# A change to a kernel

A Trainium2 kernel in raw Bass. Each change is traced through the code before it is run; then its result is given, and at the end why.

## The inputs

From the reference program:

~~~python
kernel_name = 'mk_adaln_d1_jaxref_r8_1cfd9a'
~~~

The reference program's inputs, by name, type and shape:

~~~text
L0_attn_x: float32 [4, 1024, 128]
L0_attn_Wq: float32 [128, 128]
L0_attn_bq: float32 [128]
L0_attn_Wk: float32 [128, 128]
L0_attn_bk: float32 [128]
L0_attn_Wv: float32 [128, 128]
L0_attn_bv: float32 [128]
L0_attn_Wo: float32 [128, 128]
L0_attn_bo: float32 [128]
L0_ffn_W1: float32 [8, 128, 512]
L0_ffn_b1: float32 [8, 512]
L0_ffn_W2: float32 [8, 512, 128]
L0_ffn_b2: float32 [8, 128]
L0_ffn_gate_w: float32 [128, 8]
L0_ffn_gate_b: float32 [8]
L0_ffn_temperature: float32 []
L0_c: float32 [4, 128]
L0_wmod: float32 [128, 768]
~~~

## The kernel

This version passes the check below. Parts that the changes do not touch are left out, as marked.

~~~python
from contextlib import ExitStack
import concourse.bass as bass
import numpy as np
from concourse import mybir
def adaln_block(nc, x_d, wq_d, bq_d, wk_d, bk_d, wv_d, bv_d, wo_d, bo_d,
                w1_d, b1_d, w2_d, b2_d, gw_d, gb_d, temp_d, c_d, wmod_d, out_d):
    F32, BF16, U32, F32R = mybir.dt.float32, mybir.dt.bfloat16, mybir.dt.uint32, mybir.dt.float32r
    ALU, ACT, AX = mybir.AluOpType, mybir.ActivationFunctionType, mybir.AxisListType
    ds = bass.ds
    P = 128
    B, S, D = x_d.shape
    E, _, F = w1_d.shape
    H, DK = 16, D // 16
    MOD = 6
    G = 512
    GT = G // P
    KG = S // G
    NG = B * KG
    QT = S // P
    FC = F // P
    SLOTS = 8
    ITERS = B * H // SLOTS
    QUAD = 4
    NPART = 3
    PAIRS = 6
    ROWS = PAIRS * DK
    SHIFT = 2 * ROWS
    NT = B * QT
    KROWS = SHIFT + NPART
    LAG = 3
    HW = 16
    OUTS = B * H // 2
    RING = 4
    PV, MISC = 6, 7
    W_LOADS = 13
    SCALE = 1.0 / float(np.sqrt(DK))
    EPS = 1e-5
    ctx = ExitStack()
    with ctx:
        def sb(name, shape, dt=F32):
            return ctx.enter_context(nc.sbuf_tensor(name, shape, dt))
        def sem(name):
            return ctx.enter_context(nc.semaphore(name))
        x_sb = sb("x_sb", [P, NG, GT, D])
        w1 = sb("w1", [P, 2, E, F], F32R)
        w2 = sb("w2", [P, 2, E, FC * D], F32R)
        wT = sb("wT", [P, 4, D])
        ident = sb("ident", [P, P])
        ident_b = sb("ident_b", [P, P], BF16)
        cT = sb("cT", [P, B])
        silu_t = sb("silu_t", [P, 2, B])
        siluT = sb("siluT", [P, B])
        mod_c = sb("mod_c", [P, MOD, B])
        gaB = sb("gaB", [P, B, D])
        gaboB = sb("gaboB", [P, B, D])
        gbiasB = sb("gbiasB", [P, E])
        tempB = sb("tempB", [P, 1])
        rtemp = sb("rtemp", [P, 1])
        b1c = sb("b1c", [P, E * FC])
        bq = sb("bq", [P, 1])
        bk = sb("bk", [P, 1])
        gate_w = sb("gate_w", [P, E])
        mhalf = sb("mhalf", [P, NT])
        to_rows = sb("to_rows", [P, 2, 2 * HW])
        stats = sb("stats", [P, NT, 6])
        mean = sb("mean", [P, NT])
        var = sb("var", [P, 4, NT])
        vareps = sb("vareps", [P, NT])
        rstd = sb("rstd", [P, NT])
        xn = sb("xn", [P, KG, GT, D])
        hT = sb("hT", [P, KG, G])
        qf = sb("qf", [P, KG, G])
        kf = sb("kf", [P, KG, G])
        o_st = qf
        oT = kf
        y_sb = xn
        iota_e = sb("iota_e", [P, E])
        b2c = sb("b2c", [P, E])
        gb_c = sb("gb_c", [P, 3, B])
        def placed_in(stack):
            return lambda name, shape, dt=F32: stack.enter_context(nc.sbuf_tensor(name, shape, dt))
        with ExitStack() as attention_phase:
            sa = placed_in(attention_phase)
            o_all = sa("o_all", [P, OUTS, GT, KG, 2 * DK])
            v_all = sa("v_all", [P, B * H * QT * DK])
            q_stack = sa("q_stack", [P, SLOTS, S], BF16)
            k_stack = sa("k_stack", [P, SLOTS // 2, S], BF16)
            v_stage = sa("v_stage", [P, SLOTS, QT, 32])
            rsum = sa("rsum", [P, 2, 4 * QT // 2])
            nmax = sa("nmax", [P, SLOTS, QT])
            nmax_r = sa("nmax_r", [P, SLOTS, 2, QT])
            nmax_p = sa("nmax_p", [P, SLOTS, NPART, QT], BF16)
            nmaxT = sa("nmaxT", [NPART * QT, SLOTS, P], BF16)
            with ExitStack() as start_phase:
                ss = placed_in(start_phase)
                w_raw = ss("w_raw", [P, 4, D])
                wmod = ss("wmod", [P, MOD * D])
                silu_b = ss("silu_b", [P, B, P])
                gate_t = ss("gate_t", [P, 2, B, D])
                q_parts = ss("q_parts", [P, KG, NPART, G], BF16)
                k_parts = ss("k_parts", [P, KG, NPART, G], BF16)
                bvB = ss("bvB", [P, D])
                boB = ss("boB", [P, D])
                b2_raw = ss("b2_raw", [E, D])
                b1_raw = ss("b1_raw", [E * FC, P])
            probs = sa("probs", [P, RING, S])
            w12_raw = sa("w12_raw", [P, 2, F])
            pv_sb = sa("pv_sb", [P, 2, G])
        with ExitStack() as ffn_phase:
            sf = placed_in(ffn_phase)
# ... lines 111 to 121 left out
            with ExitStack() as routing_phase:
                sr = placed_in(routing_phase)
                w_parts = sr("w_parts", [P, NT, NPART, E], BF16)
                w_rest = sr("w_rest", [P, 2, NT, E])
                hot = sr("hot", [P, 2, NG * GT, E])
# ... lines 127 to 131 left out
        psum = ctx.enter_context(nc.psum_tensor("psum", [P, 8 * 512], F32))
        def bank(n, k=1):
            return psum[:, n * 512:(n + k) * 512]
        q_dram = nc.dram_tensor("q_dram", (B * H, DK, PAIRS, S), BF16, kind="Internal").ap()
        k_dram = nc.dram_tensor("k_dram", (B * H, DK, PAIRS, S), BF16, kind="Internal").ap()
# ... lines 137 to 149 left out
        shift_loaded = [sem(f"shift_loaded{s}") for s in range(SLOTS)]
        st_ready, exp_done, mx_ready, mx_free, k_chain, nmax_split, nmaxT_ready, nmaxT_evac = (
            sem(n) for n in ("st_ready", "exp_done", "mx_ready", "mx_free", "k_chain", "nmax_split", "nmaxT_ready", "nmaxT_evac"))
        pv_done, pv_evac, oT_ready, rsum_ready, o_done, v_staged = (
            sem(n) for n in ("pv_done", "pv_evac", "oT_ready", "rsum_ready", "o_done", "v_staged"))
        o_staged, xg_ready, ao_ready, ao_evac, y_mm, y_scaled, x2_ready = (
            sem(n) for n in ("o_staged", "xg_ready", "ao_ready", "ao_evac", "y_mm", "y_scaled", "x2_ready"))
# ... lines 157 to 168 left out
        def wait_apart(eng, semaphore, value):
            eng.wait_ge(semaphore, value)
            eng.sem_inc(waits_apart, 1)
# ... lines 172 to 175 left out
        def _(sp):
            sp.sem_inc(out_stored, 16)
            for k in range(KG):
                sp.sem_inc(q_written[k], NPART * 16)
                sp.sem_inc(k_written[k], NPART * 16)
            sp.dma_start(x_sb[:, :, :, :], x_v.rearrange("g p t d -> p g (t d)")).then_inc(x_loaded, 16)
            sp.dma_start(cT[:, :], c_d.rearrange("b d -> d b"), allow_slow_non_contiguous=True).then_inc(small_loaded, 16)
# ... lines 183 to 193 left out
            with sp.Fori(0, B) as b:
                for k in range(KG):
                    for split, dram, written, copies in (
                            (q_split, q_dram, q_written, [(0, q_parts[:, k, :, :]), (3, q_parts[:, k, 0:2, :]),
                                                          (5, q_parts[:, k, 0:1, :])]),
                            (k_split, k_dram, k_written, [(at, k_parts[:, k, n:n + 1, :].broadcast_to([P, NPART - n, G]))
                                                          for n, at in enumerate((0, 3, 5))])):
                        sp.wait_ge(split, 2 + b * KG + k + 1)
# ... lines 202 to 204 left out
            for k in range(KG):
                sp.wait_ge(q_written[k], (B + 1) * NPART * 16)
                sp.wait_ge(k_written[k], (B + 1) * NPART * 16)
            def load_q(i, s):
                r = (s % 2) * ROWS
                src = q_dram[ds(i * SLOTS + s, 1), :, :, :].rearrange("a d n t -> (a d n) t")
                sp.dma_start(q_stack[r:r + ROWS, s, :], src).then_inc(q_loaded[s], 16)
            def load_k(i, s):
                src = k_dram[ds(i * SLOTS + s, 2), :, :, :].rearrange("a d n t -> (a d n) t")
                sp.dma_start(k_stack[0:SHIFT, s // 2, :], src).then_inc(k_loaded[s // 2], 16)
            def store_shift(m_count, s):
                sp.wait_ge(nmaxT_evac, 1 + m_count)
                sp.dma_start(q_stack[SHIFT:KROWS, s, :], nmaxT[:, s, :]).then_inc(shift_loaded[s], 16)
            sp.wait_ge(stacks_cleared, 3)
            for s in range(SLOTS):
                load_q(0, s)
                if s % 2 == 0:
                    load_k(0, s)
            for s in range(QUAD - 1):
                store_shift(s + 1, s)
            def attention(i, first=False, last=False):
                for s in range(SLOTS):
                    if s == 0:
                        for n, src in enumerate((w1_d[ds(i, 1), :, :].rearrange("e d f -> (e d) f"),
                                                 w2_d[ds(i, 1), :, :].rearrange("e (c f) d -> (e f) c d", f=P))):
                            dst = w12_raw[:, n, :]
                            sp.wait_ge(w_split, i + 1)
                            sp.dma_start(dst if n == 0 else dst.rearrange("p (c d) -> p c d", c=FC), src)\
                              .then_inc(w12_loaded, 16)
                    if not last or s <= QUAD:
                        store_shift(SLOTS * i + s + QUAD, (s + QUAD - 1) % SLOTS)
                    if not last:
                        sp.wait_ge(st_ready, SLOTS * 16 * i + 16 * (s + 1))
                        load_q(i + 1, s)
                        if s % 2:
                            load_k(i + 1, s - 1)
# ... lines 241 to 250 left out
        def _(pool):
# ... lines 252 to 255 left out
            def link(ins):
                chain[0] += 1
                ins.then_inc(pool_chain, 1)
                pool.wait_ge(pool_chain, chain[0])
# ... lines 260 to 280 left out
            def rstd_of(count):
                pool.wait_ge(var_ready, count)
                link(nc.gpsimd.tensor_scalar(vareps[:, :], var[:, 3, :], EPS, None, ALU.add))
                nc.gpsimd.tensor_tensor(rstd[:, :], vareps[:, :], mhalf[:, :], ALU.pow).then_inc(rstd_ready, 1)
            rstd_of(1)
            with pool.Fori(0, B) as b:
                for k in range(KG):
                    g = b * KG + k
                    pool.wait_ge(k_evac, 2 + g + 1)
                    pool.wait_ge(k_written[k], (b + 1) * NPART * 16)
                    part = [k_parts[:, k, n, :] for n in range(NPART)]
                    nc.gpsimd.tensor_tensor(kf[:, k, :], kf[:, k, :], part[0], ALU.subtract).then_inc(k_chain, 1)
                    wait_apart(pool, k_chain, g * 2 + 1)
# ... lines 294 to 296 left out
            def stage_v(i, quad, pv_count):
                wait_apart(pool, pv_done, pv_count)
                W = QUAD * QT * DK
                v_v = v_all[:, ds(i * 2 * W + quad * W, W)].rearrange("p (s a k d) -> p a s k d", a=2, k=QT, d=DK)
                for a in range(2):
                    ins = nc.gpsimd.tensor_copy(v_stage[:, quad * QUAD + a:(quad + 1) * QUAD:2, :, a * HW:a * HW + DK],
                                                v_v[:, a, :, :, :])
                ins.then_inc(v_staged, 1)
            def split_max(m, s):
                wait_apart(pool, mx_free, 2 + QT * (m + 1))
                r1, r2 = nmax_r[:, s, 0, :], nmax_r[:, s, 1, :]
                part = [nmax_p[:, s, n, :] for n in range(NPART)]
                nc.gpsimd.tensor_copy(part[0], nmax[:, s, :]).then_inc(sm_chain, 1)
                wait_apart(pool, sm_chain, 4 * m + 1)
# ... lines 311 to 318 left out
            stage_v(0, 0, RING)
            for m in range(QUAD):
                split_max(m, m)
            def attention(i, first=False, last=False):
                for s in range(SLOTS):
                    if s == 0:
                        stage_v(i, 1, RING + QT * SLOTS * i)
                    if not last or s < QUAD:
                        split_max(SLOTS * i + s + QUAD, (s + QUAD) % SLOTS)
                    if s == 2:
                        for t in range(GT):
                            xt = x_sb[:, ds(i, 1), t, :].rearrange("p a d -> p (a d)")
                            ins = nc.gpsimd.tensor_tensor(
                                xt, xt, gaboB[:, ds(i // KG, 1), :].rearrange("p a d -> p (a d)"), ALU.add)
                        ins.then_inc(xg_ready, 1)
                    if s == 5:
                        pool.wait_ge(w12_loaded, 32 * (i + 1))
                        for n, w in enumerate((w1, w2)):
                            high, low = (w[:, j, ds(i, 1), :].rearrange("p a f -> p (a f)") for j in range(2))
                            nc.gpsimd.tensor_copy(high, w12_raw[:, n, :]).then_inc(ws_chain, 1)
                            pool.wait_ge(ws_chain, 2 * i + n + 1)
                            ins = nc.gpsimd.tensor_tensor(low, w12_raw[:, n, :], high.bitcast(F32), ALU.subtract)
                        ins.then_inc(w_split, 1)
                    if s == QUAD and not last:
                        stage_v(i + 1, 0, RING + QT * (SLOTS * i + QUAD))
            attention(0, first=True)
            with pool.Fori(1, ITERS - 1) as i:
                attention(i)
            attention(ITERS - 1, last=True)
            HALF_OUTS = H // 2
            pool.wait_ge(o_done, 1 + OUTS)
            with pool.Fori(0, B) as b:
                for k in range(KG):
                    g = b * KG + k
                    wait_apart(pool, ao_ready, (b + 1) * KG)
                    for t in range(GT):
                        last = nc.gpsimd.tensor_copy(
                            o_st[:, k, t * D:(t + 1) * D].rearrange("p (a e) -> p a e", a=HALF_OUTS),
                            o_all[:, ds(b * HALF_OUTS, HALF_OUTS), t, k, :])
                    last.then_inc(o_staged, 1)
            rstd_of(2)
            link(nc.gpsimd.memset(sel[:, :, :], 0.0))
            for n in range(NPART):
                link(nc.gpsimd.affine_select(out=sel[:, :, :], in_=sel[:, :, :], compare_op=ALU.not_equal, fill=1.0,
                                             base=-n * E, pattern=[[-1, E], [0, P]], channel_multiplier=1))
            nc.gpsimd.memset(wT_parts[:, :], 0.0).then_inc(sel_ready, 1)
            with pool.Fori(0, B) as b:
                for k in range(KG):
                    g = b * KG + k
                    pool.wait_ge(h2_ready, 2 + g + 1)
                    one = [h2[:, j, ds(g * G, G)] for j in range(2)]
                    nc.gpsimd.tensor_tensor(one[1], hT[:, k, :], one[0].bitcast(F32), ALU.subtract).then_inc(h2_low, 1)
            with pool.Fori(0, NG) as g:
                for e in range(E):
                    for fc in range(FC - 1):
                        pool.wait_ge(gelu_done, 4 + (g * E + e) * FC + fc + 1)
                        u = (e % 2) * FC + fc
                        nc.gpsimd.tensor_tensor(hid_hl[:, 1, u, :], hid[:, fc, :], hid_hl[:, 0, u, :].bitcast(F32),
                                                ALU.subtract).then_inc(low_pool, 1)
        @block.scalar
        def _(act):
            act.sem_inc(hT_ready, 2)
            act.sem_inc(q_evac, 2)
            act.sem_inc(k_evac, 2)
            act.sem_inc(exp_done, 2)
            act.sem_inc(pv_evac, 1)
            act.sem_inc(nmaxT_evac, 1)
            act.sem_inc(h2_ready, 2)
            act.sem_inc(ao_evac, 2)
            act.sem_inc(gelu_done, 4)
            act.sem_inc(wb_evac, 1)
            act.sem_inc(gated, 1)
            act.wait_ge(small_loaded, 32)
            nc.scalar.activation(silu_t[:, 0, :], cT[:, :], ACT.Exp, scale=-1.0).then_inc(c_exp_done, 1)
            act.wait_ge(w_transposed, 1)
            nc.scalar.activation(wT[:, :, :].rearrange("p a b -> p (a b)"), bank(0), ACT.Copy).then_inc(wT_ready, 1)
            nc.scalar.activation(b1c[:, :], bank(1)[:, 0:E * FC], ACT.Copy).then_inc(wT_ready, 1)
            nc.scalar.activation(b2c[:, :], bank(1)[:, E * FC:E * FC + E], ACT.Copy).then_inc(wT_ready, 1)
            act.wait_ge(mod_ready, 1)
            act.wait_ge(w_loaded, W_LOADS * 16)
            def modulate(g, k, b):
                wait_apart(act, xT_ready, 2 + g + 1)
                nc.scalar.activation(hT[:, k, :], bank(k), ACT.Identity,
                                     bias=mod_c[:, 0, ds(b, 1)], scale=mod_c[:, 1, ds(b, 1)]).then_inc(hT_ready, 1)
            def project(g, k, b):
                for mm_done, split, written, full, parts, src, bias, evac in (
                        (q_mm, q_split, q_written, qf, q_parts, 2, bq, q_evac),
                        (k_mm, k_split, k_written, kf, k_parts, 4, bk, k_evac)):
                    act.wait_ge(mm_done, g + 1)
                    act.wait_ge(split, g + 1)
                    nc.scalar.activation(full[:, k, :], bank(src + k), ACT.Identity, bias=bias[:, :])
                    act.wait_ge(written[k], (b + 1) * NPART * 16)
                    nc.scalar.activation(parts[:, k, 0, :], bank(src + k), ACT.Identity,
                                         bias=bias[:, :]).then_inc(evac, 1)
            modulate(0, 0, 0)
            with act.Fori(0, B - 1) as b:
                modulate(b * KG + 1, 1, b)
                project(b * KG, 0, b)
                modulate(b * KG + 2, 0, b + 1)
                project(b * KG + 1, 1, b)
            modulate(NG - 1, 1, B - 1)
            project(NG - 2, 0, B - 1)
            project(NG - 1, 1, B - 1)
            def evac_shift(m, s):
                act.wait_ge(nmaxT_ready, m + 1)
                nc.scalar.activation(nmaxT[:, s, :], bank(MISC)[0:NPART * QT, 0:P // 2].bitcast(BF16),
                                     ACT.Copy).then_inc(nmaxT_evac, 1)
            def evac_pv(n, s):
                act.wait_ge(pv_done, RING + QT * n)
                nc.scalar.activation(pv_sb[:, s // 2 % 2, :], bank(PV), ACT.Copy).then_inc(pv_evac, 1)
            for m in range(QUAD - 1):
                evac_shift(m, m)
            def attention(i, first=False, last=False):
                for s in range(SLOTS):
                    n = SLOTS * i + s
                    for kt in range(QT):
                        act.wait_ge(pv_done, QT * n + kt + 1)
                        for half in range(2):
                            act.wait_ge(st_ready, 16 * n + 2 * kt + half + 1)
                            nc.scalar.activation(probs[:, kt % RING, half * 512:(half + 1) * 512], bank(half),
                                                 ACT.Exp, scale=SCALE).then_inc(exp_done, 1)
                        if kt == 1 and s % 2 == 0 and not (first and s == 0):
                            evac_pv(n, (s - 2) % SLOTS)
                        if kt == 6 and (not last or s <= QUAD):
                            evac_shift(n + QUAD - 1, (s + QUAD - 1) % SLOTS)
                if last:
                    evac_pv(SLOTS * i + SLOTS, SLOTS - 2)
            attention(0, first=True)
            with act.Fori(1, ITERS - 1) as i:
                attention(i)
            attention(ITERS - 1, last=True)
            with act.Fori(0, B) as b:
                for k in range(KG):
                    g = b * KG + k
                    act.wait_ge(ao_ready, KG + g + 1)
                    nc.scalar.activation(oT[:, k, :], bank(k), ACT.Copy).then_inc(ao_evac, 1)
            with act.Fori(0, B) as b:
                for k in range(KG):
                    g = b * KG + k
                    act.wait_ge(x2T_ready, 2 + g + 1)
                    wait_apart(act, h2_low, (b + 1) * KG)
                    nc.scalar.activation(hT[:, k, :], bank(4 + k), ACT.Identity,
                                         bias=mod_c[:, 3, ds(b, 1)], scale=mod_c[:, 4, ds(b, 1)])
                    nc.scalar.activation(h2[:, 0, ds(g * G, G)], bank(4 + k), ACT.Identity,
                                         bias=mod_c[:, 3, ds(b, 1)], scale=mod_c[:, 4, ds(b, 1)]).then_inc(h2_ready, 1)
            act.wait_ge(w_chain, 1)
            nc.scalar.activation(wts[:, 1, :], wts[:, 0, :], ACT.Exp).then_inc(e_exp, 1)
            act.wait_ge(sel_ready, 1)
            for n in range(NT // 8):
                act.wait_ge(wpT_ready, n + 1)
                nc.scalar.activation(wT_parts[0:NPART * E, n * 8 * P:(n + 1) * 8 * P], bank(4 + n)[0:NPART * E, :].bitcast(BF16),
                                     ACT.Copy).then_inc(wpT_evac, 1)
            def experts(g, first=False):
                for e in range(E):
                    unit = g * E + e
                    for fc in range(FC):
                        n, u = e * FC + fc, (e % 2) * FC + fc
                        act.wait_ge(h_mm, g * E * FC + n + 1)
                        if fc == 0:
                            act.wait_ge(y2_mm, unit + 1)
                        if fc < FC - 1:
                            act.wait_ge(low_pool, unit * (FC - 1) + fc + 1)
                        else:
                            act.wait_ge(low_dve, unit + 1)
                        nc.scalar.activation(hid[:, fc, :], bank(n % 4), ACT.Gelu, bias=b1c[:, n:n + 1])
                        nc.scalar.activation(hid_hl[:, 0, u, :], bank(n % 4), ACT.Gelu,
                                             bias=b1c[:, n:n + 1]).then_inc(gelu_done, 1)
                    act.wait_ge(wb_mm, unit + 1)
                    act.wait_ge(y2_evac, unit + 1)
                    nc.scalar.activation(w_bc[:, e % 2, :], bank(6), ACT.Copy).then_inc(wb_evac, 1)
                    if e == 1 and not first:
                        gate(g - 1)
            def gate(g):
                wait_apart(act, y2_evac, 2 + (g + 1) * E)
                nc.scalar.activation(acc_gb[:, :], acc[:, :], ACT.Copy,
                                     scale=gb_c[:, 0, ds(g // KG, 1)]).then_inc(gated, 1)
            experts(0, first=True)
            with act.Fori(1, NG) as g:
                experts(g)
            gate(NG - 1)
        @block.vector
        def _(dve):
            dve.sem_inc(o_done, 1)
            dve.sem_inc(q_split, 2)
            dve.sem_inc(k_split, 2)
            dve.sem_inc(v_evac, 2)
            dve.sem_inc(mx_free, 2)
            dve.sem_inc(y2_evac, 2)
            dve.sem_inc(low_dve, 1)
            dve.sem_inc(out_ready, 1)
            dve.sem_inc(g_evac, 2)
            dve.sem_inc(y_scaled, 2)
            chain = [0]
            def link(ins):
                chain[0] += 1
                ins.then_inc(dve_chain, 1)
                dve.wait_ge(dve_chain, chain[0])
            for e in range(E):
                last = nc.vector.memset(iota_e[:, e:e + 1], float(e))
# ... lines 518 to 544 left out
            def rows(g, t):
                return x_sb[:, ds(g, 1), t, :].rearrange("p a d -> p (a d)")
            def row_stats(g):
                for t in range(GT):
                    ins = nc.vector.bn_stats(stats[:, ds(g * GT + t, 1), :].rearrange("p a n -> p (a n)"), rows(g, t))
                return ins
            def row_moments():
                m0, v0, m1, v1 = (stats[:, :, n] for n in (1, 2, 4, 5))
                link(nc.vector.tensor_tensor(mean[:, :], m0, m1, ALU.add))
                link(nc.vector.tensor_tensor(var[:, 0, :], m0, m1, ALU.subtract))
                link(nc.vector.tensor_tensor(var[:, 1, :], v0, v1, ALU.add))
                link(nc.vector.tensor_tensor(var[:, 2, :], var[:, 0, :], var[:, 0, :], ALU.mult))
                link(nc.vector.tensor_scalar(var[:, 0, :], var[:, 2, :], 0.25, None, ALU.mult))
                nc.vector.scalar_tensor_tensor(var[:, 3, :], var[:, 1, :], 1.0 / D, var[:, 0, :],
                                               ALU.mult, ALU.add).then_inc(var_ready, 1)
                link(nc.vector.tensor_scalar(mean[:, :], mean[:, :], 0.5, None, ALU.mult))
            def normalise_rows(g, k, done, transposed):
                dve.wait_ge(transposed, g + 1)
                for t in range(GT):
                    one = [a[:, ds(g * GT + t, 1)] for a in (mean, rstd)]
                    ins = nc.vector.tensor_scalar(xn[:, k, t, :], rows(g, t), one[0], one[1], ALU.subtract, ALU.mult)
                ins.then_inc(done, 1)
# ... lines 567 to 573 left out
            HQ = H * QT * DK
            def split_qv(g, k, b):
                dve.wait_ge(v_mm, g + 1)
                v_v = v_all[:, ds(b * HQ, HQ)].rearrange("p (h k d) -> p k h d", h=H, k=QT)
                for t in range(GT):
                    ins = nc.vector.tensor_tensor(
# ... lines 580 to 583 left out
                dve.wait_ge(q_evac, 2 + g + 1)
                dve.wait_ge(q_written[k], (b + 1) * NPART * 16)
                part = [q_parts[:, k, n, :] for n in range(NPART)]
                nc.vector.tensor_tensor(qf[:, k, :], qf[:, k, :], part[0], ALU.subtract).then_inc(qs_chain, 1)
                dve.wait_ge(qs_chain, g * 2 + 1)
# ... lines 589 to 591 left out
            def qkv_rows(g, k):
                normalise_rows(g, k, xn_ready, xT_ready)
# ... lines 594 to 601 left out
            def reduce_max(m, s, qt):
                dve.wait_ge(mx_ready, QT * m + qt + 1)
                nc.vector.tensor_reduce(nmax[:, s, qt:qt + 1], bank(2 + 2 * (qt % 2), 2), AX.X, ALU.max,
                                        negate=True).then_inc(mx_free, 1)
            def row_sums(m, s):
                dve.wait_ge(oT_ready, m + 1)
                o_ps = bank(MISC)[:, 0:GT * 4 * HW].rearrange("p (x e) -> p x e", e=HW)
                nc.vector.reciprocal(rsum[:, s // 2 % 2, :], o_ps[:, :, DK]).then_inc(rsum_ready, 1)
            def normalise(m, s):
                dve.wait_ge(rsum_ready, m + 1)
                o_ps = bank(MISC)[:, 0:GT * 4 * HW].rearrange("p (x e) -> p x e", e=HW)
                nc.vector.tensor_tensor(
                    o_all[:, ds(m, 1), :, :, :].rearrange("p o t k (a d) -> p (o t k a) d", a=2),
                    o_ps[:, :, 0:DK],
                    rsum[:, s // 2 % 2, :].rearrange("p (x a) -> p x a", a=1).broadcast_to([P, 4 * GT, DK]),
                    ALU.mult).then_inc(o_done, 1)
            for m in range(QUAD):
                for qt in range(QT):
                    reduce_max(m, m, qt)
            def attention(i, first=False, last=False):
                for s in range(SLOTS):
                    for kt in range(QT):
                        if not last or s < QUAD:
                            reduce_max(SLOTS * i + s + QUAD, (s + QUAD) % SLOTS, kt)
                        if s % 2 == 0 and not (first and s == 0):
                            m = SLOTS // 2 * i + s // 2 - 1
                            if kt == 4:
                                row_sums(m, (s - 2) % SLOTS)
                            if kt == 5:
                                normalise(m, (s - 2) % SLOTS)
                if last:
                    row_sums(OUTS - 1, SLOTS - 2)
                    normalise(OUTS - 1, SLOTS - 2)
            attention(0, first=True)
            with dve.Fori(1, ITERS - 1) as i:
# ... lines 637 to 656 left out
            def h2_rows(g, k):
                normalise_rows(g, k, xn2_ready, x2T_ready)
            def router(g, k):
                dve.wait_ge(g_mm, g + 1)
                nc.vector.tensor_tensor(logits[:, ds(g * GT, GT), :],
                                        bank(6 + k)[:, 0:GT * E].rearrange("p (t e) -> p t e", e=E),
                                        gbiasB[:, :].rearrange("p (a e) -> p a e", a=1).broadcast_to([P, GT, E]),
                                        ALU.add).then_inc(g_evac, 1)
# ... lines 665 to 697 left out
            rest = [w_exp[:, :, :], w_rest[:, 0, :, :], w_rest[:, 1, :, :]]
            for n in range(NPART):
                ins = nc.vector.tensor_copy(w_parts[:, :, n, :], rest[n])
                if n < NPART - 1:
                    link(ins)
                    link(nc.vector.tensor_tensor(rest[n + 1], rest[n], w_parts[:, :, n, :], ALU.subtract))
            ins.then_inc(wp_ready, 1)
            def combine(g, e):
# ... lines 706 to 708 left out
                if e == 0:
                    dve.wait_ge(gated, g + 1)
                    nc.vector.scalar_tensor_tensor(acc[:, :], bank(4 + e % 2), b2c[:, e:e + 1], w_bc[:, e % 2, :],
                                                   ALU.add, ALU.mult).then_inc(y2_evac, 1)
                else:
                    nc.vector.scalar_tensor_tensor(acc_t[:, :], bank(4 + e % 2), b2c[:, e:e + 1], w_bc[:, e % 2, :],
                                                   ALU.add, ALU.mult).then_inc(acc_chain, 1)
# ... lines 716 to 718 left out
            def finish(g):
                dve.wait_ge(outT_mm, g + 1)
                dve.wait_ge(out_stored, (g + 1) * 16)
                nc.vector.tensor_tensor(out_sb[:, :, :].rearrange("p t d -> p (t d)"), bank(7),
                                        x_sb[:, ds(g, 1), :, :].rearrange("p a t d -> p (a t d)"),
                                        ALU.add).then_inc(out_ready, 1)
            def experts(g, first=False):
                for e in range(E):
                    unit = g * E + e
                    if not (first and e == 0):
                        combine(g if e else g - 1, (e - 1) % E)
                    dve.wait_ge(gelu_done, 4 + (unit + 1) * FC)
                    u = (e % 2) * FC + FC - 1
                    nc.vector.tensor_tensor(hid_hl[:, 1, u, :], hid[:, FC - 1, :], hid_hl[:, 0, u, :].bitcast(F32),
                                            ALU.subtract).then_inc(low_dve, 1)
                    if e == 3 and not first:
                        finish(g - 1)
            experts(0, first=True)
            with dve.Fori(1, NG) as g:
                experts(g)
            combine(NG - 1, E - 1)
            finish(NG - 1)
        @block.tensor
        def _(pe):
            mm = nc.tensor.matmul
            pe.sem_inc(pv_done, RING)
            pe.sem_inc(y2_mm, 2)
            pe.sem_inc(ao_ready, KG)
            pe.sem_inc(xT_ready, 2)
            pe.sem_inc(x2T_ready, 2)
            pe.wait_ge(ident_made, 2)
            pe.wait_ge(w_loaded, W_LOADS * 16)
            for n in range(4):
                nc.tensor.transpose(bank(0)[:, n * D:(n + 1) * D], w_raw[:, n, :], ident[:, :])
            nc.tensor.transpose(bank(1)[:, 0:E * FC], b1_raw[:, :], ident[0:E * FC, 0:E * FC])
            nc.tensor.transpose(bank(1)[:, E * FC:E * FC + E], b2_raw[:, :], ident[0:E, 0:E]).then_inc(w_transposed, 1)
            pe.wait_ge(silu_done, 1)
            for m in range(MOD):
                mm(bank(2)[:, m * B:(m + 1) * B], wmod[:, m * D:(m + 1) * D], siluT[:, :], start=True, stop=True)
            for b in range(B):
                last = mm(bank(3)[:, b * D:(b + 1) * D], silu_b[:, b, :], wmod[:, 2 * D:3 * D], start=True, stop=True)
            last.then_inc(mod_done, 1)
            pe.wait_ge(wT_ready, 3)
            pe.wait_ge(mod_ready, 1)
            def transpose_rows(g, k, base, ready, read, done):
                pe.wait_ge(ready, g + 1)
                pe.wait_ge(read, g + 1)
                for t in range(GT):
                    ins = nc.tensor.transpose(bank(base + k)[:, t * P:(t + 1) * P], xn[:, k, t, :], ident[:, :])
                ins.then_inc(done, 1)
            def qkv(g, k):
                pe.wait_ge(hT_ready, 2 + g + 1)
                pe.wait_ge(q_evac, g + 1)
                mm(bank(2 + k), wT[:, 0, :], hT[:, k, :], start=True, stop=True).then_inc(q_mm, 1)
                pe.wait_ge(k_evac, g + 1)
                mm(bank(4 + k), wT[:, 1, :], hT[:, k, :], start=True, stop=True).then_inc(k_mm, 1)
                pe.wait_ge(v_evac, g + 1)
                for t in range(GT):
                    ins = mm(bank(6 + k)[:, t * D:(t + 1) * D], hT[:, k, t * P:(t + 1) * P], wT[:, 2, :],
                             start=True, stop=True)
                ins.then_inc(v_mm, 1)
            def x_rows(g, k):
                transpose_rows(g, k, 0, xn_ready, hT_ready, xT_ready)
            x_rows(0, 0)
            with pe.Fori(0, B - 1) as b:
                x_rows(b * KG + 1, 1)
                qkv(b * KG, 0)
                x_rows(b * KG + 2, 0)
                qkv(b * KG + 1, 1)
            x_rows(NG - 1, 1)
            qkv(NG - 2, 0)
            qkv(NG - 1, 1)
            pe.wait_ge(q_evac, 2 + NG)
            pe.wait_ge(k_evac, 2 + NG)
            pe.wait_ge(v_evac, 2 + NG)
            def scores_for_max(i, s, m, qt, halves=(0, 1)):
                if qt == 0 and 0 in halves:
                    pe.wait_ge(q_loaded[s], 16 * (i + 1))
                    pe.wait_ge(k_loaded[s // 2], 16 * (i + 1))
                if 0 in halves:
                    pe.wait_ge(mx_free, QT * m + qt + 1)
                for half in halves:
                    last = mm(bank(2 + 2 * (qt % 2) + half), q_stack[0:SHIFT, s, qt * P:(qt + 1) * P],
                              k_stack[0:SHIFT, s // 2, half * 512:(half + 1) * 512], start=True, stop=True)
                if 1 in halves:
                    last.then_inc(mx_ready, 1)
            ORDER = 'A123B4CVDT'
            def scores(i, s, kt, half):
                n = SLOTS * i + s
                if kt == 0 and half == 0:
                    pe.wait_ge(shift_loaded[s], 16 * (i + 1))
                pe.wait_ge(exp_done, 16 * n + 2 * kt + half + 1)
                mm(bank(half), k_stack[0:KROWS, s // 2, kt * P:(kt + 1) * P],
                   q_stack[0:KROWS, s, half * 512:(half + 1) * 512], start=True, stop=True).then_inc(st_ready, 1)
            def transpose_shift(m, s, o_count):
                pe.wait_ge(nmax_split, m + 1)
                pe.wait_ge(nmaxT_evac, 1 + m)
                pe.wait_ge(o_done, 1 + o_count)
                nc.tensor.transpose(bank(MISC)[0:NPART * QT, 0:P // 2].bitcast(BF16),
                                    nmax_p[:, s, :, :].rearrange("p n t -> p (n t)"), ident_b[:, :])\
                  .then_inc(nmaxT_ready, 1)
            def transpose_out(m, s, shift_count):
                pe.wait_ge(pv_evac, 1 + m + 1)
                pe.wait_ge(nmaxT_evac, 1 + shift_count)
                pe.wait_ge(o_done, 1 + m)
                for t in range(GT):
                    last = mm(bank(MISC)[:, t * 4 * HW:(t + 1) * 4 * HW], pv_sb[:, s // 2 % 2, t * P:(t + 1) * P],
                              to_rows[:, :, :].rearrange("p h e -> p (h e)"), start=True, stop=True)
                last.then_inc(oT_ready, 1)
            def pv(i, s, kt):
                n = SLOTS * i + s
                pe.wait_ge(exp_done, 2 + 16 * n + 2 * kt + 4)
                if kt == 0:
                    if s % 2 == 0:
                        pe.wait_ge(pv_evac, 1 + SLOTS // 2 * i + s // 2)
                    if s % QUAD == 0:
                        pe.wait_ge(v_staged, 2 * i + s // QUAD + 1)
                for c in range(2):
                    for h in range(2):
                        j = 2 * c + h
                        last = mm(bank(PV)[32 * j:32 * j + 32, :], v_stage[:, s, kt + c, :],
                                  probs[:, (kt + c) % RING, h * 512:(h + 1) * 512], start=kt == 0 and s % 2 == 0, stop=kt == QT - 2 and s % 2 == 1)
                last.then_inc(pv_done, 2)
            pe.wait_ge(stacks_cleared, 3)
            for m in range(QUAD):
                for qt in range(QT):
                    scores_for_max(0, m, m, qt)
                if m:
                    transpose_shift(m - 1, m - 1, 0)
            def attention(i, first=False, last=False):
                for s in range(SLOTS):
                    n = SLOTS * i + s
                    def ahead(qt, *halves):
                        if not last or s < QUAD:
                            scores_for_max(i + (s + QUAD) // SLOTS, (s + QUAD) % SLOTS, n + QUAD, qt, halves)
                    for kt in range(0, QT, 2):
                        for tok in ORDER:
                            if tok == 'A': scores(i, s, kt, 0)
                            if tok == 'B': scores(i, s, kt, 1)
                            if tok == 'C': scores(i, s, kt + 1, 0)
                            if tok == 'D': scores(i, s, kt + 1, 1)
                            if tok == '1': ahead(kt, 0)
                            if tok == '2': ahead(kt, 1)
                            if tok == '3': ahead(kt + 1, 0)
                            if tok == '4': ahead(kt + 1, 1)
                            if tok == 'V':
                                if kt:
                                    pv(i, s, kt - 2)
                                elif not (first and s == 0):
                                    pv(i if s else i - 1, (s - 1) % SLOTS, QT - 2)
                            if tok == 'T':
                                shifts = SLOTS * i + s + QUAD - 1
                                if kt == 2 and s % 2 == 0 and not (first and s == 0):
                                    transpose_out(SLOTS // 2 * i + s // 2 - 1, (s - 2) % SLOTS,
                                                  min(shifts, B * H) if last else shifts)
                                if kt == 4 and (not last or s <= QUAD):
                                    transpose_shift(n + QUAD - 1, (s + QUAD - 1) % SLOTS, SLOTS // 2 * i + s // 2)
                if last:
                    pv(i, SLOTS - 1, QT - 2)
                    transpose_out(OUTS - 1, SLOTS - 2, B * H)
            attention(0, first=True)
            with pe.Fori(1, ITERS - 1) as i:
                attention(i)
            attention(ITERS - 1, last=True)
            pe.wait_ge(o_done, 1 + OUTS)
            with pe.Fori(0, B) as b:
                for k in range(KG):
                    g = b * KG + k
                    pe.wait_ge(o_staged, g + 1)
                    pe.wait_ge(ao_evac, g + 1)
                    for t in range(GT):
                        last = nc.tensor.transpose(bank(k)[:, t * P:(t + 1) * P], o_st[:, k, t * D:(t + 1) * D],
                                                   ident[:, :])
                    last.then_inc(ao_ready, 1)
                    pe.wait_ge(ao_evac, 2 + g + 1)
                    pe.wait_ge(y_scaled, g + 1)
                    for t in range(GT):
                        last = mm(bank(2 + k)[:, t * D:(t + 1) * D], oT[:, k, t * P:(t + 1) * P], wT[:, 3, :],
                                  start=True, stop=True)
                    last.then_inc(y_mm, 1)
            def h2_rows(g, k):
                transpose_rows(g, k, 4, xn2_ready, h2_ready, x2T_ready)
            def router(g, k):
                pe.wait_ge(h2_ready, 2 + g + 1)
                pe.wait_ge(g_evac, g + 1)
                for t in range(GT):
                    ins = mm(bank(6 + k)[:, t * E:(t + 1) * E], hT[:, k, t * P:(t + 1) * P], gate_w[:, :],
                             start=True, stop=True)
                ins.then_inc(g_mm, 1)
            h2_rows(0, 0)
            with pe.Fori(0, B - 1) as b:
                h2_rows(b * KG + 1, 1)
                router(b * KG, 0)
                h2_rows(b * KG + 2, 0)
                router(b * KG + 1, 1)
            h2_rows(NG - 1, 1)
            router(NG - 2, 0)
            router(NG - 1, 1)
            pe.wait_ge(g_evac, 2 + NG)
            pe.wait_ge(h2_low, KG + NG)
            pe.wait_ge(w_split, 1 + E)
            pe.wait_ge(wp_ready, 1)
            for n in range(NT):
                ins = nc.tensor.transpose(
                    bank(4 + n // 8)[0:NPART * E, (n % 8) * P // 2:(n % 8 + 1) * P // 2].bitcast(BF16),
                    w_parts[:, n, :, :].rearrange("p n e -> p (n e)"), ident_b[:, :])
                if n % 8 == 7:
                    ins.then_inc(wpT_ready, 1)
            pe.wait_ge(wpT_evac, NT // 8)
            pe.wait_ge(sel_ready, 1)
            PASSES = ((0, 0), (1, 0), (0, 1))
            def up(g, e):
                unit = g * E + e
                for fc in range(FC):
                    n = e * FC + fc
                    pe.wait_ge(gelu_done, g * E * FC + n + 1)
                    for j, (a, b) in enumerate(PASSES):
                        ins = mm(bank(n % 4), w1[:, a, e, fc * P:(fc + 1) * P], h2[:, b, ds(g * G, G)],
                                 start=j == 0, stop=j == 2)
                    ins.then_inc(h_mm, 1)
                pe.wait_ge(wb_evac, unit + 1)
                mm(bank(6), sel[:, e, :], wT_parts[:, ds(g * G, G)], start=True, stop=True).then_inc(wb_mm, 1)
            def down(g, e):
                unit = g * E + e
                pe.wait_ge(y2_evac, unit + 1)
                for fc in range(FC):
                    pe.wait_ge(gelu_done, 4 + unit * FC + fc + 1)
                    if fc < FC - 1:
                        pe.wait_ge(low_pool, (FC - 1) * (unit + 1) + fc + 1)
                    else:
                        pe.wait_ge(low_dve, 1 + unit + 1)
                    for j, (a, b) in enumerate(PASSES):
                        ins = mm(bank(4 + e % 2), w2[:, a, e, fc * P:(fc + 1) * P],
                                 hid_hl[:, b, (e % 2) * FC + fc, :], start=fc + j == 0, stop=fc == FC - 1 and j == 2)
                ins.then_inc(y2_mm, 1)
            def rows_again(g):
                pe.wait_ge(gated, 1 + g + 1)
                pe.wait_ge(out_ready, g + 1)
                for t in range(GT):
                    ins = nc.tensor.transpose(bank(7)[:, t * P:(t + 1) * P], acc_gb[:, t * P:(t + 1) * P], ident[:, :])
                ins.then_inc(outT_mm, 1)
            def experts(g, first=False):
                for e in range(E):
                    up(g, e)
                    if not (first and e == 0):
                        down(g if e else g - 1, (e - 1) % E)
                    if e == 2 and not first:
                        rows_again(g - 1)
            experts(0, first=True)
# ... lines 968 to 971 left out
_INS = ["L0_attn_x", "L0_attn_Wq", "L0_attn_bq", "L0_attn_Wk", "L0_attn_bk", "L0_attn_Wv", "L0_attn_bv",
        "L0_attn_Wo", "L0_attn_bo", "L0_ffn_W1", "L0_ffn_b1", "L0_ffn_W2", "L0_ffn_b2", "L0_ffn_gate_w",
        "L0_ffn_gate_b", "L0_ffn_temperature", "L0_c", "L0_wmod"]
def kernel(**inputs):
# ... lines 976 to 981 left out
    for name in _INS:
# ... lines 983 to 986 left out
        args.append(nc.dram_tensor(f"in_{name}", a.shape, _mybir.dt.from_np(a.dtype), kind="ExternalInput").ap())
    shape = inputs["L0_attn_x"].shape
    out = nc.dram_tensor("out_0", shape, _mybir.dt.float32, kind="ExternalOutput").ap()
# ... lines 990 to 993 left out
~~~

## The check

Each version is built for the chip and then run in the instruction-level simulator with its race detector on. The run must end, and the outputs must be finite and agree with the reference within bounds. A version can fail by a data race, a semaphore race, a deadlock, NaN or inf, wrong values, a read of memory that it has not written, or a refusal by the build. The simulator fills memory that was never written with NaN and refuses most reads of bytes that still belong to an earlier tile.

## Change 1, to the kernel above

~~~diff
--- before.py
+++ after.py
@@ -439,7 +439,7 @@
                                                  ACT.Exp, scale=SCALE).then_inc(exp_done, 1)
                         if kt == 1 and s % 2 == 0 and not (first and s == 0):
                             evac_pv(n, (s - 2) % SLOTS)
-                        if kt == 6 and (not last or s <= QUAD):
+                        if kt == 7 and (not last or s <= QUAD):
                             evac_shift(n + QUAD - 1, (s + QUAD - 1) % SLOTS)
                 if last:
                     evac_pv(SLOTS * i + SLOTS, SLOTS - 2)
@@ -812,8 +812,8 @@
                    q_stack[0:KROWS, s, half * 512:(half + 1) * 512], start=True, stop=True).then_inc(st_ready, 1)
             def transpose_shift(m, s, o_count):
                 pe.wait_ge(nmax_split, m + 1)
+                pe.wait_ge(o_done, 1 + o_count)
                 pe.wait_ge(nmaxT_evac, 1 + m)
-                pe.wait_ge(o_done, 1 + o_count)
                 nc.tensor.transpose(bank(MISC)[0:NPART * QT, 0:P // 2].bitcast(BF16),
                                     nmax_p[:, s, :, :].rearrange("p n t -> p (n t)"), ident_b[:, :])\
                   .then_inc(nmaxT_ready, 1)
@@ -871,7 +871,7 @@
                                 if kt == 2 and s % 2 == 0 and not (first and s == 0):
                                     transpose_out(SLOTS // 2 * i + s // 2 - 1, (s - 2) % SLOTS,
                                                   min(shifts, B * H) if last else shifts)
-                                if kt == 4 and (not last or s <= QUAD):
+                                if kt == 6 and (not last or s <= QUAD):
                                     transpose_shift(n + QUAD - 1, (s + QUAD - 1) % SLOTS, SLOTS // 2 * i + s // 2)
                 if last:
                     pv(i, SLOTS - 1, QT - 2)
~~~

### Trace

1. The hunks in order.
 - Hunk 1 (scalar `attention`): `evac_shift(n + 3, ...)` moves from after the exps of kt = 6 to after those of kt = 7. It touches bank MISC (7), `nmaxT`, `nmaxT_ready` and `nmaxT_evac`.
 - Hunk 2 (tensor `transpose_shift`): the waits on `o_done` and `nmaxT_evac` swap places.
 - Hunk 3 (tensor `attention`): `transpose_shift` moves from the T token of the kt = 4 pass to that of kt = 6. It touches bank 7, `nmax_p` and `nmaxT_ready`.

2. Hunk 1 against hunk 3: can ACT and PE wait on each other? In slot n, PE's kt = 6 pass follows `ORDER = 'A123B4CVDT'`: A and B score kt 6, C and D score kt 7, V is `pv(i, s, 4)`, and T is last. D waits `exp_done` ≥ 16n + 14 + 1 + 1 = 16n + 16. With the initial 2, that is 16n + 14 exps, so everything through kt = 6, and none of kt 7. ACT has no evacuation before those exps now. ACT at kt = 7 waits `pv_done` ≥ 8n + 8. Less RING = 4, that is 8n + 4, reached by `pv(i, s, 2)` in the kt = 4 pass. ACT then needs `st_ready` 16n + 15 and 16n + 16, both issued before T. Only afterwards does it wait `nmaxT_ready` ≥ n + 4, which T supplies. T needs nothing from ACT's kt = 7, so no cycle forms here.

3. T's own waits, with m = n + 3.
 - `nmax_split` ≥ n + 4: Pool runs `split_max(n + 3)` in its slot n − 1, after `mx_free` for scores that PE issued in slot n − 1. For slot 0 of i = 0, the opening `split_max(3, 3)` supplies it. The split's own increment is on an unprinted line and is unchanged.
 - `nmaxT_evac` ≥ n + 4: the initial 1 plus evacuations 0 to n + 2. The last is ACT's kt = 7 in slot n − 1, already ahead of all of slot n's exps.
 - `o_done` ≥ 1 + 4i + s // 2: at s = 2, i = 1 this is 6, so outputs 0 to 4 are done. Output 4 is normalised by DVE at kt = 5 of that slot, after `reduce_max` for kt 5, whose scores are issued in PE's kt = 4 pass. `transpose_out` in the kt = 2 pass precedes it. All are upstream of T.

4. Does the wait swap matter? Both waits sit before the same transpose on one queue, and both thresholds are monotone counts. Neither is satisfied by what follows the other wait, so both conditions hold before the write in either order.

5. Does bank 7 get overwritten early? The sequence in an even slot is `transpose_out` at kt = 2, DVE's two reads at kt 4 and 5, the shift transpose at kt = 6, and ACT's read at kt = 7. The transpose waits `o_done`, which closes DVE's reads. In the next even slot `transpose_out` waits `nmaxT_evac` ≥ 1 + n + 3, meaning evacuations through m = n + 2, the one made in slot n − 1 at kt = 7. That precedes ACT's slot-n exps, so it is reachable. The PSUM page of the Trainium skill forbids two engines in one bank and quadrant at once. These completion semaphores keep them apart.

6. Is the shift still in place when used? SP's `store_shift(n + 4, (s + 3) % 8)` waits `nmaxT_evac` ≥ n + 5, which is m = n + 3 evacuated at the end of slot n. PE needs `shift_loaded[(s + 3) % 8]` in slot n + 3, two whole slots later. SP then goes to `load_q(i + 1, s)` for scores first read in slot n + 4, so a later SP does not stall anything that SP itself needs.

7. Reuse of `nmax_p[:, s + 3]`: Pool rewrites it with `split_max(n + 11)` after `mx_free` for scores in slot n + 7, issued on PE after this transpose. The tensor page of the Trainium skill says matmuls complete in program order, so the read is over. `nmaxT` slot reuse is also 8 slots later: PE's scores waited for the old store, and ACT's following exps waited on those scores.

8. Ends. First trip: the prologue still does m = 0, 1, 2 on PE, ACT and SP. Slot 0 transposes m = 3 with `o_done` ≥ 1, which the initial increment meets. Middle: slot 7 of i transposes m = 8i + 10 and ACT evacuates it in its own slot 7, so counts match across the `Fori` edge. Last: both conditions keep `s <= QUAD`, giving m up to 8i + 7, a total of B·H evacuations. At s = 6, `min(8i + 9, B * H)` = 8i + 8, met by slot 4's evacuation.

9. The riskiest new spot is ACT's wait after the kt = 7 exps. PE's T being placed after D, with D needing only exps through kt = 6, closes it. Bank 7 is closed by the `o_done` and `nmaxT_evac` waits. No fault remains, and the forecast is a pass.

Verdict before the run: it passes the check (chance of passing: 95 in 100).

### Result

The version passed the check.

## Why change 1 passed

A near version failed with a data race:

~~~text
PsumBankConflict: PSUM bank conflict (core 0): PE WRITE(psum) and the earlier DVE READ(psum) both use PSUM bank 7, partitions 0-31, and nothing orders them: the earlier instruction is DVE instruction #214 and engine PE is only synchronized with DVE instructions through #212.
Prior Instruction I-4053 : DVE Reciprocal wait:S[oT_ready]>=1 out=[dt.float32@rsum_set:[[32, 128], [1, 16]]] in=[dt.float32@psum_set+3592:[[4096, 128], [16, 16]]]  update:S[rsum_ready]++1
[cut]
~~~

From that version to this one (the hunks that bear on the fault; 2 others are left out):

~~~diff
--- before.py
+++ after.py
@@ -33,5 +33,4 @@
     RING = 4
     PV, MISC = 6, 7
-    SHIFT_AT = 4 * (D // 2)
     W_LOADS = 13
     SCALE = 1.0 / float(np.sqrt(DK))
@@ -423,5 +422,5 @@
             def evac_shift(m, s):
                 act.wait_ge(nmaxT_ready, m + 1)
-                nc.scalar.activation(nmaxT[:, s, :], bank(MISC)[0:NPART * QT, SHIFT_AT:SHIFT_AT + P // 2].bitcast(BF16),
+                nc.scalar.activation(nmaxT[:, s, :], bank(MISC)[0:NPART * QT, 0:P // 2].bitcast(BF16),
                                      ACT.Copy).then_inc(nmaxT_evac, 1)
             def evac_pv(n, s):
@@ -812,12 +811,14 @@
                 mm(bank(half), k_stack[0:KROWS, s // 2, kt * P:(kt + 1) * P],
                    q_stack[0:KROWS, s, half * 512:(half + 1) * 512], start=True, stop=True).then_inc(st_ready, 1)
-            def transpose_shift(m, s):
+            def transpose_shift(m, s, o_count):
                 pe.wait_ge(nmax_split, m + 1)
+                pe.wait_ge(o_done, 1 + o_count)
                 pe.wait_ge(nmaxT_evac, 1 + m)
-                nc.tensor.transpose(bank(MISC)[0:NPART * QT, SHIFT_AT:SHIFT_AT + P // 2].bitcast(BF16),
+                nc.tensor.transpose(bank(MISC)[0:NPART * QT, 0:P // 2].bitcast(BF16),
                                     nmax_p[:, s, :, :].rearrange("p n t -> p (n t)"), ident_b[:, :])\
                   .then_inc(nmaxT_ready, 1)
-            def transpose_out(m, s):
+            def transpose_out(m, s, shift_count):
                 pe.wait_ge(pv_evac, 1 + m + 1)
+                pe.wait_ge(nmaxT_evac, 1 + shift_count)
                 pe.wait_ge(o_done, 1 + m)
                 for t in range(GT):
@@ -867,11 +868,13 @@
                                     pv(i if s else i - 1, (s - 1) % SLOTS, QT - 2)
                             if tok == 'T':
+                                shifts = SLOTS * i + s + QUAD - 1
                                 if kt == 2 and s % 2 == 0 and not (first and s == 0):
-                                    transpose_out(SLOTS // 2 * i + s // 2 - 1, (s - 2) % SLOTS)
-                                if kt == 4 and (not last or s <= QUAD):
-                                    transpose_shift(n + QUAD - 1, (s + QUAD - 1) % SLOTS)
+                                    transpose_out(SLOTS // 2 * i + s // 2 - 1, (s - 2) % SLOTS,
+                                                  min(shifts, B * H) if last else shifts)
+                                if kt == 6 and (not last or s <= QUAD):
+                                    transpose_shift(n + QUAD - 1, (s + QUAD - 1) % SLOTS, SLOTS // 2 * i + s // 2)
                 if last:
                     pv(i, SLOTS - 1, QT - 2)
-                    transpose_out(OUTS - 1, SLOTS - 2)
+                    transpose_out(OUTS - 1, SLOTS - 2, B * H)
             attention(0, first=True)
             with pe.Fori(1, ITERS - 1) as i:
~~~

Bank 7 (`MISC`) holds both the output rows written by `transpose_out` and the shift written by `transpose_shift`. In an even slot, other than slot 0 of the first round and slot 6 of the last (which writes no shift), PE writes the rows in the kt = 2 pass, DVE reads them in `row_sums` and `normalise`, and PE then writes the shift. `pe.wait_ge(o_done, 1 + o_count)` keeps this right, because `normalise` waits `rsum_ready` and increments `o_done`, so both DVE reads have finished.

The near version's `transpose_shift` lacks that wait. Its message names the DVE Reciprocal waiting `oT_ready`>=1, the row sums of output 0, and a PE write in bank 7, partitions 0-31. PE had synchronized only through DVE #212, and the read is #214. The PE write is likely the first round's slot 2 `transpose_shift`, at kt = 4 there; the message does not name it. Its 24 partitions lie in the reported quadrant.

That version put the shift at `SHIFT_AT`, 4 * 64 = 256, just past the 256 columns of rows. Separate columns do not help: the PSUM page and the message both count by bank and partitions. Here the wait needs `o_done` ≥ 2 in that slot, so output 0 is finished. In the other direction, `pe.wait_ge(nmaxT_evac, 1 + shift_count)` holds the rows until ACT has read the previous shift.

On a chip. No chip run of this version is shown, and a pass in the simulator leaves that open.

The trace in hindsight. The forecast was right. Step 5, with the counts in step 3, decided the bank 7 risk; step 2 closed the possible wait cycle, and the run confirms that none forms. One statement in step 2 is false: "ACT has no evacuation before those exps now". In even slots other than the first, `evac_pv` runs at kt = 1, before the kt = 7 exps; it waits `pv_done` ≥ 4 + 8n, reached by the previous slot's last `pv`, so the conclusion stands. The other counts check: 16n + 14 exps before D, `o_done` ≥ 6 at i = 1, s = 2, and evacuations through m = n + 2 before `transpose_out`. The `nmax_split` part of step 3 rests on the left-out end of `split_max`.

To carry over. When a transpose into a shared PSUM bank moves to another point of the schedule, check that it still waits for completion of every other engine's read of that bank and quadrant, even at different columns, and that the moved reader's wait cannot close a cycle with the writer.
